# A change to a kernel

A Trainium2 kernel in Tile for eight cores. Each change is traced through the code before it is run; then its result is given, and at the end why.

## The inputs

From the reference program:

~~~python
kernel_name = 'mk_sandwich_d1_jaxref_r4_c7c149'
~~~

The reference program's inputs, by name, type and shape, before any split over the cores:

~~~text
L0_attn_x: bfloat16 [2, 4096, 256]
L0_attn_rms_w: bfloat16 [256]
L0_attn_W_in: bfloat16 [256, 1024]
L0_attn_conv_w: bfloat16 [512, 1, 4]
L0_attn_conv_b: bfloat16 [512]
L0_attn_W_x: bfloat16 [512, 544]
L0_attn_W_dt: bfloat16 [512, 512]
L0_attn_A_log: bfloat16 [512, 16]
L0_attn_W_out: bfloat16 [512, 256]
L0_ffn_router_w1: bfloat16 [256, 128]
L0_ffn_router_w2: bfloat16 [128, 16]
L0_ffn_w1: bfloat16 [16, 256, 512]
L0_ffn_w2: bfloat16 [16, 256, 512]
L0_ffn_w3: bfloat16 [16, 512, 256]
~~~

## The kernel

This version passes the check below. Parts that the changes do not touch are left out, as marked.

~~~python
import numpy as np
import concourse.bass as bass
from concourse import mybir
from concourse.kernels.custom_comms.mesh import tile_mesh_allgather_device, tile_mesh_alltoall_device
BF = mybir.dt.bfloat16
F = mybir.dt.float32
U32 = mybir.dt.uint32
AL = mybir.AluOpType
ACT = mybir.ActivationFunctionType
AX = mybir.AxisListType
ET = mybir.EngineType
G8 = [list(range(8))]
NS = [128, 256, 256, 256, 128]
OF = [0, 128, 384, 640, 896]
NP = len(NS)
EPS = 1e-5
HC_POOL = (2, 5)
def input_shard_spec():
    ax = ("core_a", "core_b", "hbm")
    return {"L0_ffn_w1": (ax, None, None), "L0_ffn_w2": (ax, None, None), "L0_ffn_w3": (ax, None, None)}
def _tables():
    p = np.arange(128)
    e, R, s = p // 64, (p // 8) % 8, p % 8
    b = R // 4
    L = p // 32
    same = (L[:, None] == L[None, :])
# ... lines 27 to 30 left out
    of, n = np.array(OF)[k], np.array(NS)[k]
# ... lines 32 to 45 left out
    for c in range(8):
        for R_ in range(8):
            for e_ in range(2):
                for mine in range(2):
                    pc[c, 8 + (R_ * 2 + e_) * 2 + mine] = (R_, e_) < (c, mine)
    return cst, mats, pc, tail
def kernel(tc, ins, outs):
    nc = tc.nc
    V, S, P, T = nc.vector, nc.scalar, nc.gpsimd, nc.tensor
    I = {k.replace("L0_attn_", "").replace("L0_ffn_", ""): v for k, v in ins.items()}
# ... lines 56 to 66 left out
    with tc.sbuf_pool(name="c", bufs=1) as C, tc.tile_pool(name="ps", bufs=1, space=bass.MemoryType.PSUM) as PS, \
         tc.tile_pool(name="dr", bufs=1, space=bass.MemoryType.DRAM) as D, \
         tc.sbuf_pool(name="sm", bufs=1) as SM:
        wpool = tc.sbuf_pool(name="w", bufs=1)
        W = wpool.__enter__()
        def mm(name="mm"):
            return PS.tile([128, 512], F, name=name, tag="mm", bufs=2)
        def mb(name="mb"):
            return PS.tile([128, 512], F, name=name, tag="mb", bufs=1)
        order = tc.manual_schedule(engines={ET.Pool, ET.SP, ET.DVE})
        order.__enter__()
        xa = C.tile([128, 8, 256], BF, name="xa")
        xh = C.tile([12, 2, 256], BF, name="xh")
        nc.sync.dma_start(xa[:, 0], xf[bass.ds(base1, 128), :])
        nc.sync.dma_start(xh[0:3, 0], xf[bass.ds(hoff, 3), :])
        mats = C.tile([128, 4, 128], F, name="mats")
        S.dma_start(mats[:], mats_d[:, :].rearrange("p (a m) -> p a m", a=4))
        ident, same, tri, spread = (mats[:, i, :] for i in range(4))
        wxf = W.tile([128, 4, 512], BF, name="wxf", tag="u", bufs=3)
        S.dma_start(wxf[:], I["W_x"][:, 0:512].rearrange("(j p) m -> p j m", p=128))
        win = C.tile([128, 2, 1024], BF, name="win")
        S.dma_start(win[:], I["W_in"][:, :].rearrange("(k p) m -> p k m", p=128))
        wdt = W.tile([128, 4, 512], BF, name="wdt", tag="u", bufs=3)
        S.dma_start(wdt[:], I["W_dt"][:, :].rearrange("(j p) m -> p j m", p=128))
        wbc = C.tile([128, 4, 32], BF, name="wbc")
        cw = C.tile([128, 4, 4], BF, name="cw")
        rmsw = C.tile([128, 2], BF, name="rmsw")
        nc.sync.dma_start(rmsw[:], I["rms_w"][:].rearrange("(k p) -> p k", p=128))
        pc = C.tile([128, 40], F, name="pc")
# ... lines 96 to 98 left out
        def piece_base(k):
            return (base1 if NS[k] == 128 else base2) + 4 * OF[k]
        def load_x(k):
            o, n = OF[k] // 128, NS[k]
            nc.sync.dma_start(xa[:, o:o + n // 128], xf[bass.ds(piece_base(k), n), :].rearrange("(h p) d -> p h d", p=128))
        cb = C.tile([128, 4], BF, name="cb")
        nc.sync.dma_start(cb[:], I["conv_b"][:].rearrange("(j p) -> p j", p=128))
        load_x(1)
        for k in range(1, NP):
            nc.sync.dma_start(xh[3 * k - 3:3 * k, 1], xf[bass.ds(piece_base(k) - 3, 3), :])
        nc.sync.dma_start(wbc[:], I["W_x"][:, 512:544].rearrange("(j p) m -> p j m", p=128))
        ala = C.tile([64, 16], BF, name="ala")
        for j in range(4):
            o = nc.sync.snap(pid * 16 + j * 128)
            nc.sync.dma_start(ala[16 * j:16 * j + 16, :], I["A_log"][:, :][bass.ds(o, 16), :])
        for k in range(2, NP):
            load_x(k)
        wout = C.tile([128, 4, 256], BF, name="wout")
        rw1 = C.tile([128, 2, 128], BF, name="rw1")
        rw2 = C.tile([128, 16], BF, name="rw2")
        cst = C.tile([128, 8], F, name="cst")
        tl = C.tile([128, 52], F, name="tl")
        rw1f = C.tile([128, 2, 128], F, name="rw1f")
        rw2f = C.tile([128, 16], F, name="rw2f")
        wpr = C.tile([128, 2, 4, 512], F, name="wpr")
        winf = C.tile([128, 2, 512], F, name="winf")
        cwb = W.tile([128, 512, 4], BF, name="cwb", tag="hc", bufs=3)
        S.dma_start(cwb[:], I["conv_w"][:, :, :].rearrange("c o k -> (o c k)").unsqueeze(0).to_broadcast([128, 2048]).rearrange("p (c k) -> p c k", k=4))
        def mkwpr():
            for kt in range(2):
                for t in range(4):
                    (V if t % 2 else P).tensor_tensor(wpr[:, kt, t, :], win[:, kt, 0:512], cwb[:, :, t], AL.mult)
                V.tensor_copy(winf[:, kt, :], win[:, kt, 512:1024])
        def late_loads():
            nc.sync.dma_start(wout[:], I["W_out"][:, :].rearrange("(j p) m -> p j m", p=128))
            nc.sync.dma_start(rw1[:], I["router_w1"][:, :].rearrange("(k p) m -> p k m", p=128))
            nc.sync.dma_start(rw2[:], I["router_w2"][:, :])
            nc.sync.dma_start(cst[:], cst_d[:, :])
            nc.sync.dma_start(tl[:], tail_d[:, :])
            P.tensor_copy(rw1f[:], rw1[:])
            P.tensor_copy(rw2f[:], rw2[:])
        negh = C.tile([128, 16], F, name="negh")
        V.memset(negh[:], -0.5)
        mv = C.tile([128, 10, 2], F, name="mv")
        V.memset(mv[:], 1.0)
        rr = C.tile([128, 10], F, name="rr")
        ss = C.tile([128, 10], F, name="ss")
        nm = C.tile([128, 10], F, name="nm")
        sel = C.tile([128, 2, 8, 128], BF, name="sel")
        sel1 = C.tile([64, 8, 8], F, name="sel1")
        nA = C.tile([128, 8], F, name="nA")
        ysel = C.tile([128, 8, 2, 128], BF, name="ysel")
        nmask = C.tile([128, 16], F, name="nmask")
        V.memset(sel[:], 0.0)
        V.memset(ysel[:], 0.0)
        P.memset(sel1[:], 1.0)
        P.affine_select(sel1[:], sel1[:], pattern=[[-8, 8], [-1, 8]], compare_op=AL.is_equal, fill=0.0, base=0, channel_multiplier=1)
        P.memset(nmask[:], 1.0)
        P.affine_select(nmask[:], nmask[:], pattern=[[-8, 16]], compare_op=AL.is_ge, fill=0.0, base=0, channel_multiplier=1)
        P.affine_select(nmask[:], nmask[:], pattern=[[8, 16]], compare_op=AL.is_ge, fill=0.0, base=7, channel_multiplier=-1)
        V.tensor_copy(sel[0:64, 0].rearrange("c j (n d) -> c j n d", d=8), sel1[:].unsqueeze(2).to_broadcast([64, 8, 16, 8]))
        identb = C.tile([128, 128], BF, name="identb")
        V.tensor_copy(identb[:], ident)
        V.tensor_copy(sel[64:128, 1], sel[0:64, 0])
        def bn(dst, src, n):
            st = SM.tile([128, 6], F, name="st", tag="st", bufs=6)
            V.bn_stats(st[:n], src)
            V.bn_aggr(dst, st[:n])
        def col(i):
            return i + 1 if i else 0
        va = SM.tile([128, 10], F, name="va")
        def scales(c0, n):
            v_, m_ = va[:, c0:c0 + n], mv[:, c0:c0 + n, 1]
            r_, s_ = rr[:, c0:c0 + n], ss[:, c0:c0 + n]
            V.tensor_scalar(v_, m_, EPS, None, AL.add)
            P.tensor_tensor(r_, v_, negh[:, 0:n], AL.pow)
            yield
            V.tensor_tensor(v_, r_, r_, AL.mult)
            V.tensor_tensor(v_, v_, m_, AL.mult)
            V.tensor_scalar(v_, v_, EPS, None, AL.add)
            P.tensor_tensor(v_, v_, negh[:, 0:n], AL.pow)
            yield
            V.tensor_tensor(s_, v_, r_, AL.mult)
            V.scalar_tensor_tensor(nm[:, c0:c0 + n], mv[:, c0:c0 + n, 0], -1.0, s_, AL.mult, AL.mult)
        cwf = C.tile([128, 4, 4], F, name="cwf")
        rmsf = C.tile([128, 2], F, name="rmsf")
        rmsm = C.tile([128, 2], F, name="rmsm")
        cbf = C.tile([128, 4], F, name="cbf")
        diag = C.tile([128, 4, 4, 128], BF, name="diag")
        def mkdiag(j):
            for t in range(4):
                V.tensor_scalar(diag[:, j, t, :], identb[:], cwf[:, j, t:t + 1], None, AL.mult)
        wxt = W.tile([128, 4, 512], BF, name="wxt", tag="u", bufs=3)
        for kt in range(4):
            pt = PS.tile([128, 512], BF, name="ptx", tag="dp", bufs=3)
            for j in range(4):
                T.transpose(pt[:, j * 128:j * 128 + 128], wxf[:, j, kt * 128:kt * 128 + 128], identb[:])
            S.copy(wxt[:, kt, :], pt[:])
        wc = C.tile([128, 4, 512], BF, name="wc")
        def mkwc(j):
            pt = PS.tile([128, 512], F, name="pwc", tag="dp", bufs=3)
            for kt in range(4):
                T.matmul(pt[:], wxt[:, kt, j * 128:j * 128 + 128], wdt[:, kt, :], start=(kt == 0), stop=(kt == 3))
            S.copy(wc[:, j, :], pt[:])
        bn(mv[:, 0, :], xa[:, 0, :], 128)
        bn(mv[0:3, 1, :], xh[0:3, 0], 3)
        g = scales(0, 2)
        next(g)
        V.tensor_copy(rmsf[:], rmsw[:])
        V.tensor_scalar(rmsm[:], rmsf[:], pc[:, 0:1], None, AL.mult)
        next(g)
        V.tensor_copy(cwf[:], cw[:])
        mkdiag(0)
        for _ in g:
            pass
        hal = C.tile([128, 2, 15], F, name="hal")
        def halo(w):
            n, p0 = (3, 0) if w == 0 else (12, 3)
            c = 1 if w == 0 else 9
            xnh = C.tile([12, 256], F, name=f"xnh{w}")
            V.tensor_scalar(xnh[:n], xh[0:n, w], mv[0:n, c, 0:1], ss[0:n, c:c + 1], AL.subtract, AL.mult)
            yield
            ph = mb("ph")
            for kt in range(2):
                T.transpose(ph[:, kt * 12:kt * 12 + n], xnh[:n, kt * 128:kt * 128 + 128], ident[0:n, 0:n])
            yield
            rm = rmsm if w == 0 else rmsf
            for kt in range(2):
                V.tensor_scalar(hal[:, kt, p0:p0 + n], ph[:, kt * 12:kt * 12 + n], rm[:, kt:kt + 1], None, AL.mult)
            yield
        def late_consts():
            pa = PS.tile([128, 8, 16], F, name="pa", tag="mb", bufs=1)
            for j in range(8):
                T.matmul(pa[:, j, :], sel[0:64, 0, j, :], ala[:], start=True, stop=True)
            am = C.tile([128, 8, 16], F, name="am")
            V.tensor_tensor(am[:], pa[:], nmask[:].unsqueeze(1).to_broadcast([128, 8, 16]), AL.mult)
            V.tensor_reduce(nA[:], am[:], AX.X, AL.add)
            pt = PS.tile([128, 8, 64], BF, name="pt", tag="mb", bufs=1)
            for j in range(8):
                T.transpose(pt[:, j, :], sel[0:64, 0, j, :], identb[0:64, 0:64])
            V.tensor_copy(ysel[:, :, 0, 0:64], pt[:])
            V.tensor_copy(ysel[:, :, 1, 64:128], pt[:])
        hlast = C.tile([128, 8, 2], BF, name="hlast")
        lg = C.tile([16, 1024], F, name="lg")
        xalld = D.tile([8192, 256], BF, name="xalld")
        outf = out[:, :, :].rearrange("b t d -> (b t) d")
        st_ = {}
        def front(k):
            n, i0 = NS[k], OF[k] // 128
            nt = n // 128
            first = k == 0
            xn = W.tile([128, nt, 256], F, name="xn", tag="xn", bufs=2)
            for h in range(nt):
                c = col(i0 + h)
                if first:
                    V.tensor_scalar(xn[:, h, :], xa[:, i0 + h, :], mv[:, c, 0:1], ss[:, c:c + 1], AL.subtract, AL.mult)
                else:
                    S.activation(xn[:, h, :], xa[:, i0 + h, :], ACT.Identity, bias=nm[:, c:c + 1], scale=ss[:, c:c + 1])
            yield
            xnT = mm("xnT")[:, 0:2 * n].rearrange("p (k t) -> p k t", k=2)
# ... lines 259 to 262 left out
            xs = W.tile([128, 4, n], F, name="xs", tag="xs", bufs=1)
            xsh = W.tile([128, 4, n], BF, name="xsh", tag="xsh", bufs=1)
            xsl = W.tile([128, 4, n], BF, name="xsl", tag="xsl", bufs=1)
            sres = W.tile([128, 4, n], F, name="sres", tag="sres", bufs=3)
            st_["sres", k] = sres
            both = W.tile([128, 2, 4, n], BF, name="both", tag="both", bufs=2)
            if not first:
                for _ in front2(k, n, xnT, xs, xsh, xsl, sres, both):
                    yield
                return
            xhi = W.tile([128, 2, n + 4], BF, name="xhi", tag="xhi", bufs=2)
            xlo = W.tile([128, 2, n + 4], BF, name="xlo", tag="xlo", bufs=2)
# ... lines 275 to 282 left out
            ph_ = W.tile([128, 4, n + 4], BF, name="xph", tag="x2", bufs=2)
            pl_ = W.tile([128, 4, n + 4], BF, name="xpl", tag="x2", bufs=2)
            def w_in(dst, j, lo, hi):
                m = 0
                for xx in (xhi, xlo):
                    for kt in range(2):
                        T.matmul(dst, win[:, kt, j * 128:j * 128 + 128], xx[:, kt, lo:hi], start=(m == 0), stop=(m == 3))
                        m += 1
            def pre(j):
                pm = mm("pm")
                w_in(pm[:, 0:n + 3], j, 0, n + 3)
                return pm
            def hi_(j, pm):
                S.copy(ph_[:, j, 0:n + 3], pm[:, 0:n + 3])
            def lo_(j, pm):
                V.tensor_tensor(pl_[:, j, 0:n + 3], pm[:, 0:n + 3], ph_[:, j, 0:n + 3], AL.subtract)
            def conv(jj):
                pm = mm("cv")
                for j2 in range(2):
                    j = jj * 2 + j2
                    m = 0
                    for xx in (ph_, pl_):
                        for t in range(4):
                            T.matmul(pm[:, j2 * n:j2 * n + n], diag[:, j, t, :], xx[:, j, t:t + n], start=(m == 0), stop=(m == 7))
                            m += 1
                return pm
            def silu(jj, pm):
                for j2 in range(2):
                    j = jj * 2 + j2
                    S.activation(xs[:, j, :], pm[:, j2 * n:j2 * n + n], ACT.Silu, bias=cbf[:, j:j + 1])
            def split(jj):
                j = slice(2 * jj, 2 * jj + 2)
                (V if first else P).tensor_tensor(xsl[:, j, :], xs[:, j, :], xsh[:, j, :], AL.subtract)
            def xshc(jj):
                j = slice(2 * jj, 2 * jj + 2)
                (V.tensor_copy if first else S.copy)(xsh[:, j, :], xs[:, j, :])
            def res(jj):
                pm = mm("rs")
                for j2 in range(2):
                    w_in(pm[:, j2 * n:j2 * n + n], 4 + jj * 2 + j2, 3, n + 3)
                return pm
            def res_act(jj, pm):
                S.activation(sres[:, jj * 2:jj * 2 + 2, :], pm[:, 0:2 * n].rearrange("p (a t) -> p a t", a=2), ACT.Silu)
            def dtm(jj):
                pm = mm("dt")
                for j2 in range(2):
                    j = jj * 2 + j2
                    m = 0
                    for xx in (xsh, xsl):
                        for kt in range(4):
                            T.matmul(pm[:, j2 * n:j2 * n + n], wc[:, kt, j * 128:j * 128 + 128], xx[:, kt, :], start=(m == 0), stop=(m == 7))
                            m += 1
                return pm
            def dta(jj, pm):
                S.activation(both[:, 0, jj * 2:jj * 2 + 2, :], pm[:, 0:2 * n].rearrange("p (a t) -> p a t", a=2), ACT.Softplus)
            def dtx(jj):
                V.tensor_tensor(both[:, 1, jj * 2:jj * 2 + 2, :], both[:, 0, jj * 2:jj * 2 + 2, :], xsh[:, jj * 2:jj * 2 + 2, :], AL.mult)
# ... lines 340 to 362 left out
            c1 = conv(1)
            r0 = None if first else res(0)
            yield
            silu(1, c1)
            if not first:
                res_act(0, r0)
                r1 = res(1)
            yield
            xshc(1)
            if not first:
                res_act(1, r1)
            yield
# ... lines 375 to 384 left out
            bc = W.tile([32, n], BF, name="bc", tag="bc", bufs=2)
# ... lines 386 to 389 left out
            bcd = D.tile([32, 8, n], BF, name=f"bcd{k}")
# ... lines 391 to 396 left out
            bd = D.tile([2, 64, 8, n], BF, name=f"bd{k}")
            tile_mesh_alltoall_device(tc, bd[:], both[:], "R (S a) q j t -> S q (j a) R t", replica_groups=G8, stream="a")
            st_[k] = (bd, bcd)
            yield
            if first:
# ... lines 402 to 406 left out
        def front2(k, n, xnT, xs, xsh, xsl, sres, both):
            xc = W.tile([128, 2, n + 4], F, name="xc", tag="xc", bufs=2)
            for kt in range(2):
                S.activation(xc[:, kt, 3:n + 3], xnT[:, kt, :], ACT.Copy, scale=rmsf[:, kt:kt + 1])
            V.tensor_copy(xc[:, :, 0:3], hal[:, :, 3 * k:3 * k + 3])
            yield
            cv = []
            for jj in range(2):
                pm = mm("cv")
                cv.append(pm)
                for j2 in range(2):
                    j = jj * 2 + j2
                    for th in range(2):
                        for t in (2 * th, 2 * th + 1):
                            for kt in range(2):
                                T.matmul(pm[:, j2 * n:j2 * n + n], wpr[:, kt, t, j * 128:j * 128 + 128], xc[:, kt, t:t + n],
                                         start=(t == 0 and kt == 0), stop=(t == 3 and kt == 1))
                        if n == 256 or th:
                            yield
            for j in range(4):
                S.activation(xs[:, j, :], cv[j // 2][:, (j % 2) * n:(j % 2) * n + n], ACT.Silu, bias=cbf[:, j:j + 1])
            yield
            for jj in range(2):
                S.copy(xsh[:, 2 * jj:2 * jj + 2, :], xs[:, 2 * jj:2 * jj + 2, :])
            yield
            yield
            for jj in range(2):
                j = slice(2 * jj, 2 * jj + 2)
                P.tensor_tensor(xsl[:, j, :], xs[:, j, :], xsh[:, j, :], AL.subtract)
            yield
            pb = mm("bcp")
            m = 0
            for xx in (xsh, xsl):
                for kt in range(4):
                    T.matmul(pb[0:32, 0:n], wbc[:, kt, :], xx[:, kt, :], start=(m == 0), stop=(m == 7))
                    m += 1
            def dtm(jj, pm, j2):
                j = jj * 2 + j2
                m = 0
                for xx in (xsh, xsl):
                    for kt in range(4):
                        T.matmul(pm[:, j2 * n:j2 * n + n], wc[:, kt, j * 128:j * 128 + 128], xx[:, kt, :], start=(m == 0), stop=(m == 7))
                        m += 1
            d = [mm("dt")]
            dtm(0, d[0], 0)
            dtm(0, d[0], 1)
            yield
            bc = W.tile([32, n], BF, name="bc", tag="bc", bufs=2)
            S.copy(bc[:], pb[0:32, 0:n])
            d.append(mm("dt"))
            dtm(1, d[1], 0)
            dtm(1, d[1], 1)
            yield
            bcd = D.tile([32, 8, n], BF, name=f"bcd{k}")
            tile_mesh_allgather_device(tc, bcd[:], bc[:], "R n t -> S n R t", replica_groups=G8, stream="a")
            for jj in range(2):
                S.activation(both[:, 0, jj * 2:jj * 2 + 2, :], d[jj][:, 0:2 * n].rearrange("p (a t) -> p a t", a=2), ACT.Softplus)
            yield
            for jj in range(2):
                V.tensor_tensor(both[:, 1, jj * 2:jj * 2 + 2, :], both[:, 0, jj * 2:jj * 2 + 2, :], xsh[:, jj * 2:jj * 2 + 2, :], AL.mult)
            yield
            bd = D.tile([2, 64, 8, n], BF, name=f"bd{k}")
            tile_mesh_alltoall_device(tc, bd[:], both[:], "R (S a) q j t -> S q (j a) R t", replica_groups=G8, stream="a")
            st_[k] = (bd, bcd)
            yield
            rs_ = []
            for jj in range(2):
                pm = mm("rs")
                rs_.append(pm)
                for j2 in range(2):
                    j = jj * 2 + j2
                    for kt in range(2):
                        T.matmul(pm[:, j2 * n:j2 * n + n], winf[:, kt, j * 128:j * 128 + 128], xc[:, kt, 3:n + 3], start=(kt == 0), stop=(kt == 1))
                yield
            for jj in range(2):
                S.activation(sres[:, jj * 2:jj * 2 + 2, :], rs_[jj][:, 0:2 * n].rearrange("p (a t) -> p a t", a=2), ACT.Silu)
            yield
        SL = [(k, j) for k in range(NP) for j in range(8)]
        dxs, us, aa, hhs, hcs, kk = {}, {}, {}, {}, {}, {}
        def loads(k):
            n = NS[k]
            bd, bcd = st_[k]
            bb = W.tile([128, 8 * n], BF, name="bb", tag="bb", bufs=2)
            cc = W.tile([128, 8 * n], BF, name="cc", tag="cc", bufs=2)
            dts = W.tile([128, 4 * n], BF, name="dts", tag="dts", bufs=2)
            for b in range(2):
                nc.sync.dma_start(dts[64 * b:64 * b + 64, :], bd[0, :, 4 * b:4 * b + 4].rearrange("c r t -> c (r t)"))
            nc.sync.dma_start(bb[:], bcd[0:16].rearrange("n r t -> n (r t)").unsqueeze(1).to_broadcast([16, 8, 8 * n]))
            kk[k] = (bb, cc, dts)
        def load_cc(k):
            n = NS[k]
            nc.sync.dma_start(kk[k][1][:], st_[k][1][16:32].rearrange("n r t -> n (r t)").unsqueeze(1).to_broadcast([16, 8, 8 * n]))
        def load_dx(s):
            k, j = s
            n = NS[k]
            if j == 0:
                loads(k)
            dx = W.tile([128, 8 * n], BF, name="dx", tag="dx", bufs=3)
            nc.sync.dma_start(dx[:], st_[k][0][1, 8 * j:8 * j + 8].rearrange("d r t -> d (r t)").unsqueeze(0).to_broadcast([16, 8, 8 * n]))
            dxs[s] = dx
            if j == 0:
                load_cc(k)
        def mul_u(s):
            k, j = s
            n = NS[k]
            u = W.tile([128, 8 * n], BF, name="u", tag="u", bufs=3)
            (V if s == (0, 0) else P).tensor_tensor(u[:], dxs[s][:], kk[k][0][:], AL.mult)
            us[s] = u
        def decay(s, b):
            k, j = s
            L = 4 * NS[k]
            a = W.tile([128, L], F, name="a", tag="a", bufs=4)
            for q in range(L // 512):
                dp = PS.tile([128, 512], F, name="dp", tag="dp", bufs=3)
                T.matmul(dp[:], sel[:, b, j, :], kk[k][2][:, q * 512:q * 512 + 512], start=True, stop=True)
                S.activation(a[:, q * 512:q * 512 + 512], dp[:], ACT.Exp, scale=nA[:, j:j + 1])
            aa[s, b] = a
        def scan(s, b):
            k, j = s
            L = 4 * NS[k]
            if b == 0:
                hhs[s] = W.tile([128, 2 * L], BF, name="hh", tag="hh", bufs=3)
            V.tensor_tensor_scan(hhs[s][:, b * L:b * L + L], aa[s, b][:], us[s][:, b * L:b * L + L],
                                 0.0 if k == 0 else hlast[:, j, b:b + 1], AL.mult, AL.add)
        def keep(s):
            k, j = s
            if k < NP - 1:
                V.tensor_copy(hlast[:, j, :], hhs[s][:].rearrange("p (b t) -> p b t", b=2)[:, :, 4 * NS[k] - 1])
        def mul_c(s):
            k, j = s
            hcs[s] = W.tile([128, 8 * NS[k]], BF, name="hc", tag="hc", bufs=3)
            (P if j in HC_POOL else V).tensor_tensor(hcs[s][:], hhs[s][:], kk[k][1][:], AL.mult)
        def outp(s):
            k, j = s
            L = 4 * NS[k]
            if j == 0:
                st_["yp", k] = [PS.tile([128, 512], F, name=f"yp{b}", tag=f"yp{b}", bufs=1) for b in range(2)]
            yp = st_["yp", k]
            nq = L // 512
            for b in range(2):
                for q in range(nq):
                    T.matmul(yp[b][:], ysel[:, j, q, :], hcs[s][:, b * L + q * 512:b * L + q * 512 + 512],
                             start=(j == 0 and q == 0), stop=(j == 7 and q == nq - 1))
        def ycopy(k):
            n = NS[k]
            y64 = W.tile([64, 8, n], F, name="y64", tag="y64", bufs=1)
            w = 512 // n
            for b in range(2):
                for q in range(4 * n // 512):
                    r = 4 * b + w * q
                    S.copy(y64[:, r:r + w, :], st_["yp", k][b][64 * q:64 * q + 64, :].rearrange("p (a t) -> p a t", a=w))
            st_["y64", k] = y64
        def ysend(k):
            n = NS[k]
            yr = W.tile([128, 4, n], F, name="yr", tag="yr", bufs=1)
            tile_mesh_alltoall_device(tc, yr[:], st_["y64", k][:], "R (j a) S t -> S (R a) j t", sizes={"j": 4}, replica_groups=G8, stream="b")
            st_["y", k] = yr
        def ln_rstd(src, tag):
            m2 = SM.tile([128, 2], F, name="m2", tag="m2" + tag, bufs=4)
            bn(m2[:], src, 128)
            r2 = SM.tile([128, 1], F, name="r2", tag="r2" + tag, bufs=4)
            V.tensor_scalar(r2[:], m2[:, 1:2], EPS, None, AL.add)
            P.tensor_tensor(r2[:], r2[:], negh[:, 0:1], AL.pow)
            return m2, r2
        copies = []
        def dump(k):
            n = NS[k]
            for b in range(2):
                r0 = 8 * OF[k] + 4 * b * n
                cp = nc.sync.dma_start(out[b, 4 * OF[k]:4 * OF[k] + 4 * n, :], xalld[r0:r0 + 4 * n, :])
                copies.append(cp)
        def back(k):
            n, i0 = NS[k], OF[k] // 128
            nt = n // 128
            last = k == NP - 1
            yr = st_["y", k]
            yg = W.tile([128, 4, n], BF, name="yg", tag="yg", bufs=1)
            (V if last else P).tensor_tensor(yg[:], yr[:], st_["sres", k][:], AL.mult)
            yield
            if not last:
                yield
                yield
                yield
            po = mb("po")
            for h in range(nt):
                for kt in range(4):
                    T.matmul(po[:, h * 256:h * 256 + 256], yg[:, kt, h * 128:h * 128 + 128], wout[:, kt, :], start=(kt == 0), stop=(kt == 3))
            yield
            if not last:
                yield
                yield
            o = W.tile([128, nt, 256], F, name="o", tag="o", bufs=1)
            m2 = SM.tile([128, 2, 2], F, name="m2b", tag="m2b", bufs=2)
            r2 = SM.tile([128, 2], F, name="r2b", tag="r2b", bufs=2)
            nb = SM.tile([128, 2], F, name="nbb", tag="nbb", bufs=2)
            for h in range(nt):
                c = col(i0 + h)
                V.scalar_tensor_tensor(o[:, h, :], xa[:, i0 + h, :], rr[:, c:c + 1], po[:, h * 256:h * 256 + 256], AL.mult, AL.add)
            yield
            def stats(src, m2, r2):
                for h in range(nt):
                    bn(m2[:, h, :], src[:, h, :], 128)
                V.tensor_scalar(r2[:, 0:nt], m2[:, 0:nt, 1], EPS, None, AL.add)
            def power(r2):
                P.tensor_tensor(r2[:, 0:nt], r2[:, 0:nt], negh[:, 0:nt], AL.pow)
            def norm(dst, src, m2, r2, nb):
                if last:
                    for h in range(nt):
                        V.tensor_scalar(dst[:, h, :], src[:, h, :], m2[:, h, 0:1], r2[:, h:h + 1], AL.subtract, AL.mult)
                    return
                V.scalar_tensor_tensor(nb[:, 0:nt], m2[:, 0:nt, 0], -1.0, r2[:, 0:nt], AL.mult, AL.mult)
                for h in range(nt):
                    S.activation(dst[:, h, :], src[:, h, :], ACT.Identity, bias=nb[:, h:h + 1], scale=r2[:, h:h + 1])
            stats(o, m2, r2)
            yield
            if not last:
                yield
            power(r2)
            yield
            x1 = W.tile([128, nt, 256], F, name="x1", tag="x1", bufs=1)
            norm(x1, o, m2, r2, nb)
            yield
            if not last:
                yield
                yield
            V.tensor_tensor(x1[:], x1[:], xa[:, i0:i0 + nt, :], AL.add)
            yield
            xb = W.tile([128, nt, 256], BF, name="xb", tag="xb", bufs=2)
            S.copy(xb[:], x1[:])
            m3 = SM.tile([128, 2, 2], F, name="m3b", tag="m3b", bufs=2)
            r3 = SM.tile([128, 2], F, name="r3b", tag="r3b", bufs=2)
            nb3 = SM.tile([128, 2], F, name="nb3", tag="nb3", bufs=2)
            stats(x1, m3, r3)
            yield
            if not last:
                yield
            power(r3)
            yield
            xr = xalld[8 * OF[k]:8 * OF[k] + 8 * n, :].rearrange("(r t) d -> r t d", r=8)
            tile_mesh_allgather_device(tc, xr, xb[:], "R p h d -> S R (h p) d", replica_groups=G8, stream="c")
            yield
            x2 = W.tile([128, nt, 256], F, name="x2", tag="o", bufs=1)
            norm(x2, x1, m3, r3, nb3)
            yield
            x1T = mb("x1T")[:, 0:2 * n].rearrange("p (k t) -> p k t", k=2)
            for h in range(nt):
                for kt in range(2):
                    T.transpose(x1T[:, kt, h * 128:h * 128 + 128], x2[:, h, kt * 128:kt * 128 + 128], ident)
            yield
            x1c = W.tile([128, 2, n], F, name="x1c", tag="o", bufs=1)
            (V.tensor_copy if last else S.copy)(x1c[:], x1T)
            yield
            pm = mb("pr")
            for kt in range(2):
                T.matmul(pm[:, 0:n], rw1f[:, kt, :], x1c[:, kt, :], start=(kt == 0), stop=(kt == 1))
            yield
            hd = W.tile([128, n], F, name="hd", tag="hd", bufs=1)
            S.activation(hd[:], pm[:, 0:n], ACT.Silu)
            yield
            pm = mb("pl")
            T.matmul(pm[0:16, 0:n], rw2f[:], hd[:], start=True, stop=True)
            yield
            (V.tensor_copy if last else S.copy)(lg[:, OF[k]:OF[k] + n], pm[0:16, 0:n])
            if not last:
                dump(k)
            yield
        def step(g, m=1):
            for _ in range(m):
                if g is not None and next(g, "end") == "end":
                    return None
            return g
        def drain(g):
            while g is not None:
                g = step(g)
        def stats_rest():
            for i in (1, 2):
                bn(mv[:, col(i), :], xa[:, i, :], 128)
            bn(mv[0:12, 9, :], xh[:, 1], 12)
            yield
            for i in range(3, 8):
                bn(mv[:, col(i), :], xa[:, i, :], 128)
            for _ in scales(2, 8):
                yield
            yield
            for _ in halo(1):
                yield
        h0 = halo(0)
        f0 = front(0)
        f0 = step(f0)
        h0 = step(h0)
        mkwc(0)
        f0 = step(f0)
        h0 = step(h0)
        V.tensor_copy(cbf[:], cb[:])
        h0 = step(h0)
        f0 = step(f0)
        f0 = step(f0)
        mkdiag(1)
        f0 = step(f0)
        mkwc(1)
        f0 = step(f0)
        mkdiag(2)
        f0 = step(f0)
        mkdiag(3)
        f0 = step(f0)
        mkwc(2)
        f0 = step(f0)
        f0 = step(f0)
        f0 = step(f0)
        f0 = step(f0)
        mkwc(3)
        sr = stats_rest()
        while 0 not in st_:
            f0 = step(f0)
            if f0 is not None:
                sr = step(sr)
        late_consts()
        mkwpr()
        S.activation(nA[:], nA[:], ACT.Exp)
        V.tensor_scalar(nA[:], nA[:], -1.0, None, AL.mult)
        drain(sr)
        load_dx(SL[0])
        load_dx(SL[1])
        load_dx(SL[2])
        drain(f0)
        fr, bk = front(1), None
        fr = step(fr, 8)
        mul_u(SL[0])
        mul_u(SL[1])
        decay(SL[0], 0)
        decay(SL[0], 1)
        late_loads()
        prev, delayed = None, []
        for g, s in enumerate(SL):
            k, j = s
            nxt = SL[g + 1] if g + 1 < len(SL) else None
            def chores(nf, nb):
                nonlocal fr, bk
                fr = step(fr, nf)
                bk = step(bk, nb)
            if j == 1 and k > 0:
                bk = back(k - 1)
            if g + 3 < len(SL):
                while SL[g + 3][1] == 0 and SL[g + 3][0] not in st_:
                    fr = step(fr)
                load_dx(SL[g + 3])
            if g + 2 < len(SL):
                mul_u(SL[g + 2])
            scan(s, 0)
            if nxt:
                decay(nxt, 0)
            chores(1, 1)
            ready = [t for t in delayed]
            delayed = []
            for t in ready:
                outp(t)
            if prev is not None:
                mul_c(prev)
                if prev[1] in HC_POOL:
                    delayed.append(prev)
                else:
                    outp(prev)
                if prev[1] == 7:
                    ycopy(prev[0])
            chores(1, 1)
            scan(s, 1)
            if nxt:
                decay(nxt, 1)
            chores(1, 1)
            keep(s)
            chores(1, 1)
            if j == 0 and k > 0:
                ysend(k - 1)
            prev = s
            if j == 7:
                drain(bk)
                bk = None
                drain(fr)
                fr = front(k + 2) if k + 2 < NP else None
        mul_c(prev)
        outp(prev)
        ycopy(NP - 1)
        ysend(NP - 1)
        drain(back(NP - 1))
        order.__exit__(None, None, None)
        wpool.__exit__(None, None, None)
        wpool = tc.sbuf_pool(name="w2", bufs=1, reuse_waits="tile")
        W = wpool.__enter__()
        w1 = W.tile([128, 2, 2, 512], BF, name="w1")
        w2 = W.tile([128, 2, 2, 512], BF, name="w2")
        w3 = W.tile([128, 2, 4, 256], BF, name="w3")
        lgd = D.tile([2, 8, 1024], F, name="lgd")
        tile_mesh_alltoall_device(tc, lgd[:], lg[:], "R (S e) t -> S e R t", replica_groups=G8, stream="a")
        lt = W.tile([128, 128], F, name="lt")
        nc.sync.dma_start(lt[:], lgd[:].rearrange("e r (s f) -> (e r s) f", s=8))
        dump(NP - 1)
        for e in range(2):
            nc.sync.dma_start(w1[:, e], I["w1"][e].rearrange("(k p) f -> p k f", p=128))
            nc.sync.dma_start(w2[:, e], I["w2"][e].rearrange("(k p) f -> p k f", p=128))
            nc.sync.dma_start(w3[:, e], I["w3"][e].rearrange("(k p) f -> p k f", p=128))
        dat = W.tile([128, 136], F, name="dat")
        idx = W.tile([128, 64], U32, name="idx")
        io = W.tile([128, 256], F, name="io")
        P.iota(io[:], pattern=[[1, 256]], base=0, channel_multiplier=0, allow_small_or_imprecise_dtypes=True)
        iop = W.tile([128, 2], F, name="iop")
        P.iota(iop[:], pattern=[[128, 2]], base=0, channel_multiplier=1, allow_small_or_imprecise_dtypes=True)
        V.tensor_copy(dat[:, 129:131], cst[:, 0:2])
        lsel, smask, lone = tl[:, 0:4], tl[:, 4:36], tl[0:64, 36:52].rearrange("p (l m) -> p l m", l=4)
        t64a = W.tile([4, 200], F, name="t64a")
        lws, ca = [lt], None
        cas = [W.tile([4, 256], F, name=f"ca{i}") for i in range(7)]
        def cut(i):
            V.max(t64a[:, 8 * i:8 * i + 8], ca)
            if i < 7:
                V.match_replace(cas[i][:], t64a[:, 8 * i:8 * i + 8], ca, -3.0e38)
                return cas[i][:]
        for i in range(8):
            V.max(dat[:, 8 * i:8 * i + 8], lws[i][:])
            if i == 0:
                rh = W.tile([128, 32, 8], F, name="rh")
# ... lines 827 to 831 left out
            if i < 7:
                lw = W.tile([128, 128], F, name=f"lw{i}")
# ... lines 834 to 840 left out
        m8 = W.tile([64, 4, 8], F, name="m8")
        for l in range(4):
            V.max(m8[:, l, :], pv[0:64, 32 * l:32 * l + 32])
        xr_ = W.tile([64, 4, 136], F, name="xr_")
# ... lines 845 to 859 left out
        t64 = W.tile([4, 64], F, name="t64")
# ... lines 861 to 866 left out
        thr = W.tile([128, 1], F, name="thr")
        V.tensor_copy(thr[:], ps_[:, 63:64])
        V.tensor_scalar(dat[:, 131:132], ps_[:, 0:1], -1.0, None, AL.mult)
        cnt = W.tile([128, 1], F, name="cnt")
        junk = W.tile([128, 64], F, name="junk")
        V.tensor_scalar(junk[:], dat[:, 0:64], thr[:], 0.0, AL.is_ge, AL.add, accum_out=cnt[:])
        ex = W.tile([128, 128], F, name="ex")
        zp = W.tile([128, 1], F, name="zp")
        S.activation(ex[:], lt[:], ACT.Exp, bias=dat[:, 131:132], accum_out=zp[:])
        se = W.tile([128, 1], F, name="se")
# ... lines 877 to 880 left out
        en = W.tile([128, 1], F, name="en")
        V.tensor_tensor(en[:], dat[:, 128:129], cnt[:], AL.add)
        V.tensor_tensor(en[:], en[:], cst[:, 3:4], AL.min)
        p1 = W.tile([128, 256], F, name="p1")
        t1 = W.tile([128, 256], F, name="t1")
# ... lines 886 to 889 left out
        rd = W.tile([128, 1], F, name="rd")
        V.scalar_tensor_tensor(rd[:], pz[:, 0:1], 1e-9, se[:], AL.mult, AL.add)
        V.reciprocal(dat[:, 132:133], rd[:])
        ids = W.tile([128, 2], F, name="ids")
        idg = W.tile([128, 2], U32, name="idg")
        ido = W.tile([128, 2], F, name="ido")
        wgt = W.tile([128, 2], F, name="wgt")
        xg = W.tile([128, 2, 256], BF, name="xg")
        for e in range(2):
            pg = mm("pg")
            T.matmul(pg[:, 0:133], p1[:, e * 128:e * 128 + 128], dat[:, 0:133], start=True, stop=True)
            rs = SM.tile([128, 4], F, name="rs", tag="rs", bufs=2)
            V.tensor_tensor(rs[:, 0:1], iop[:, e:e + 1], pg[:, 128:129], AL.subtract)
            j1 = SM.tile([128, 64], F, name="j1", tag="j1", bufs=2)
# ... lines 904 to 910 left out
            zz = SM.tile([128, 2], F, name="zz", tag="zz", bufs=2)
# ... lines 912 to 914 left out
        ids8 = W.tile([128, 8, 2], F, name="ids8")
        tile_mesh_allgather_device(tc, ids8[:], ids[:], "R p e -> S p R e", replica_groups=G8, stream="a")
        rows = W.tile([128, 2, 256], BF, name="rows")
        lns = [ln_rstd(xg[:, e, :], "c") for e in range(2)]
        xT, g1, g2, ga, gv = {}, {}, {}, {}, {}
        for e in range(2):
            m2, r2 = lns[e]
            xl = W.tile([128, 256], F, name="xl", tag="xl", bufs=2)
# ... lines 923 to 926 left out
            xT[e] = W.tile([128, 2, 128], BF, name="xT", tag="xT", bufs=2)
            S.copy(xT[e][:], pt[:, 0:256].rearrange("p (k t) -> p k t", k=2))
        for e in range(2):
            g1[e] = PS.tile([128, 512], F, name="g1", tag="dp", bufs=3)
            g2[e] = PS.tile([128, 512], F, name="g2", tag=f"yp{e}", bufs=1)
# ... lines 932 to 935 left out
            ga[e] = W.tile([128, 512], F, name="ga", tag="ga", bufs=2)
            S.activation(ga[e][:], g1[e][:], ACT.Silu)
            gv[e] = W.tile([128, 4, 128], BF, name="gv", tag="gv", bufs=2)
            V.tensor_tensor(gv[e][:].rearrange("p f t -> p (f t)"), ga[e][:], g2[e][:], AL.mult)
        pe = PS.tile([128, 512], F, name="pe", tag="dp", bufs=3)
# ... lines 941 to 944 left out
        rows8 = W.tile([128, 8, 2, 256], BF, name="rows8")
        tile_mesh_allgather_device(tc, rows8[:], rows[:], "R p e d -> S p R e d", replica_groups=G8, stream="a")
        idb = W.tile([128, 2, 128], F, name="idb")
# ... lines 948 to 951 left out
        idr = W.tile([128, 256], F, name="idr")
        V.tensor_copy(idr[:], pi[:, 0:256])
        pcb = W.tile([128, 32], BF, name="pcb")
        V.tensor_copy(pcb[:], pc[:, 8:40])
        mt = W.tile([128, 8, 2, 256], BF, name="mt")
# ... lines 957 to 968 left out
        iou = W.tile([128, 2], U32, name="iou")
        V.tensor_copy(iou[:], ido[:])
        ido8 = W.tile([128, 8, 2], U32, name="ido8")
        tile_mesh_allgather_device(tc, ido8[:], iou[:], "R p e -> S p R e", replica_groups=G8, stream="b")
        its = []
        for R in range(8):
            for e in range(2):
                it = W.tile([128, 1], U32, name=f"it{R}{e}")
                S.copy(it[:], ido8[:, R, e:e + 1])
                its.append(it)
        fin = [W.tile([128, 256], BF, name=f"fin{e}") for e in range(2)]
        scat = []
        for e in range(2):
# ... lines 982 to 988 left out
            cf = W.tile([128, 256], F, name="cf", tag="cf", bufs=2)
            V.tensor_scalar(cf[:], pf[:, 0:256], m2[:, 0:1], r2[:], AL.subtract, AL.mult)
            V.tensor_tensor(fin[e][:], cf[:], xg[:, e, :], AL.add)
            fin8 = W.tile([128, 8, 256], BF, name=f"fin8{e}")
            tile_mesh_allgather_device(tc, fin8[:], fin[e][:], "R p d -> S p R d", replica_groups=G8, stream="c" if e else "a")
            for R in range(8):
                sc = P.indirect_dma_start(out=outf, out_offset=bass.IndirectOffsetOnAxis(ap=its[R * 2 + e][:], axis=0), in_=fin8[:, R, :], in_offset=None,
# ... lines 996 to 998 left out
                for c_ in copies:
                    tc.add_manual_dep(sc.ins, c_.ins.name, mybir.DependencyInfo(mybir.DependencyClass.Sync, mybir.DependencyReason.DATA), reason="rows written before")
# ... lines 1001 to 1003 left out
~~~

## The check

Each version is built for the chip and then run in the instruction-level simulator with its race detector on. The run must end, and the outputs must be finite and agree with the reference within bounds. A version can fail by a data race, a semaphore race, a deadlock, NaN or inf, wrong values, a read of memory that it has not written, or a refusal by the build. The simulator fills memory that was never written with NaN and refuses most reads of bytes that still belong to an earlier tile. Tile gives a tile its slot at its first write; tiles of one tag take their slots in the order in which the code first writes them, while other ready work may be reordered; a deadlock over slots is found when the kernel is built.

## Change 1, to the kernel above

~~~diff
--- before.py
+++ after.py
@@ -127,8 +127,8 @@
         def mkwpr():
             for kt in range(2):
                 for t in range(4):
-                    (V if t % 2 else P).tensor_tensor(wpr[:, kt, t, :], win[:, kt, 0:512], cwb[:, :, t], AL.mult)
-                V.tensor_copy(winf[:, kt, :], win[:, kt, 512:1024])
+                    P.tensor_tensor(wpr[:, kt, t, :], win[:, kt, 0:512], cwb[:, :, t], AL.mult)
+                P.tensor_copy(winf[:, kt, :], win[:, kt, 512:1024])
         def late_loads():
             nc.sync.dma_start(wout[:], I["W_out"][:, :].rearrange("(j p) m -> p j m", p=128))
             nc.sync.dma_start(rw1[:], I["router_w1"][:, :].rearrange("(k p) m -> p k m", p=128))
@@ -165,7 +165,7 @@
             V.bn_stats(st[:n], src)
             V.bn_aggr(dst, st[:n])
         def col(i):
-            return i + 1 if i else 0
+            return i + 2 if i else 0
         va = SM.tile([128, 10], F, name="va")
         def scales(c0, n):
             v_, m_ = va[:, c0:c0 + n], mv[:, c0:c0 + n, 1]
@@ -214,7 +214,7 @@
         hal = C.tile([128, 2, 15], F, name="hal")
         def halo(w):
             n, p0 = (3, 0) if w == 0 else (12, 3)
-            c = 1 if w == 0 else 9
+            c = 1 if w == 0 else 2
             xnh = C.tile([12, 256], F, name=f"xnh{w}")
             V.tensor_scalar(xnh[:n], xh[0:n, w], mv[0:n, c, 0:1], ss[0:n, c:c + 1], AL.subtract, AL.mult)
             yield
@@ -433,7 +433,7 @@
             for jj in range(2):
                 j = slice(2 * jj, 2 * jj + 2)
                 P.tensor_tensor(xsl[:, j, :], xs[:, j, :], xsh[:, j, :], AL.subtract)
-            yield
+                yield
             pb = mm("bcp")
             m = 0
             for xx in (xsh, xsl):
@@ -595,6 +595,7 @@
             if not last:
                 yield
                 yield
+                yield
             o = W.tile([128, nt, 256], F, name="o", tag="o", bufs=1)
             m2 = SM.tile([128, 2, 2], F, name="m2b", tag="m2b", bufs=2)
             r2 = SM.tile([128, 2], F, name="r2b", tag="r2b", bufs=2)
@@ -623,6 +624,8 @@
                 yield
             power(r2)
             yield
+            if not last:
+                yield
             x1 = W.tile([128, nt, 256], F, name="x1", tag="x1", bufs=1)
             norm(x1, o, m2, r2, nb)
             yield
@@ -678,18 +681,20 @@
         def drain(g):
             while g is not None:
                 g = step(g)
-        def stats_rest():
+        def stats_next():
             for i in (1, 2):
                 bn(mv[:, col(i), :], xa[:, i, :], 128)
-            bn(mv[0:12, 9, :], xh[:, 1], 12)
-            yield
+            bn(mv[0:12, 2, :], xh[:, 1], 12)
+            for _ in scales(2, 3):
+                yield
+            yield
+            for _ in halo(1):
+                yield
+        def stats_rest():
             for i in range(3, 8):
                 bn(mv[:, col(i), :], xa[:, i, :], 128)
-            for _ in scales(2, 8):
-                yield
-            yield
-            for _ in halo(1):
-                yield
+            for _ in scales(5, 5):
+                pass
         h0 = halo(0)
         f0 = front(0)
         f0 = step(f0)
@@ -702,39 +707,46 @@
         f0 = step(f0)
         f0 = step(f0)
         mkdiag(1)
+        mkwpr()
         f0 = step(f0)
         mkwc(1)
+        sr = step(stats_next())
         f0 = step(f0)
         mkdiag(2)
         f0 = step(f0)
         mkdiag(3)
+        sr = step(sr)
         f0 = step(f0)
         mkwc(2)
         f0 = step(f0)
-        f0 = step(f0)
-        f0 = step(f0)
+        sr = step(sr)
+        f0 = step(f0)
+        sr = step(sr)
+        f0 = step(f0)
+        sr = step(sr)
         f0 = step(f0)
         mkwc(3)
-        sr = stats_rest()
+        drain(sr)
+        late_consts()
+        f0 = step(f0)
+        f0 = step(f0)
+        f0 = step(f0)
+        fr, bk = front(1), None
         while 0 not in st_:
             f0 = step(f0)
-            if f0 is not None:
-                sr = step(sr)
-        late_consts()
-        mkwpr()
+            fr = step(fr) if 0 not in st_ else fr
+        stats_rest()
         S.activation(nA[:], nA[:], ACT.Exp)
         V.tensor_scalar(nA[:], nA[:], -1.0, None, AL.mult)
-        drain(sr)
         load_dx(SL[0])
         load_dx(SL[1])
         load_dx(SL[2])
         drain(f0)
-        fr, bk = front(1), None
-        fr = step(fr, 8)
         mul_u(SL[0])
         mul_u(SL[1])
         decay(SL[0], 0)
         decay(SL[0], 1)
+        fr = step(fr, 4)
         late_loads()
         prev, delayed = None, []
         for g, s in enumerate(SL):
@@ -745,6 +757,7 @@
                 fr = step(fr, nf)
                 bk = step(bk, nb)
             if j == 1 and k > 0:
+                drain(bk)
                 bk = back(k - 1)
             if g + 3 < len(SL):
                 while SL[g + 3][1] == 0 and SL[g + 3][0] not in st_:
@@ -779,10 +792,9 @@
                 ysend(k - 1)
             prev = s
             if j == 7:
-                drain(bk)
-                bk = None
                 drain(fr)
                 fr = front(k + 2) if k + 2 < NP else None
+        drain(bk)
         mul_c(prev)
         outp(prev)
         ycopy(NP - 1)
~~~

### Trace

1. The hunks in order.
 - `mkwpr`: all eight products and both `winf` copies go to Pool. Touches `wpr`, `winf`, `win`, `cwb`.
 - `col`: tile i>0 uses column i+2. `halo`: window 1 uses column 2 instead of 9. Touches columns of `mv`, `ss`, `rr`, `nm`.
 - `front2`: a yield after each `xsl` half.
 - `back`: two extra yields when not last.
 - `stats_rest` is split into `stats_next` (columns 2 to 4 and halo 1) and a plain function (columns 5 to 9).
 - Prologue: `mkwpr`, halo 1 and `late_consts` come earlier; `front(1)` starts before `front(0)` has set `st_[0]`. Tags `mm`, `mb`, `xs`, `xc`.
 - Main loop: `drain(bk)` moves from j == 7 to j == 1, plus one after the loop.

2. Pool legality. `wpr`, `win`, `cwb` and `winf` are all SBUF tiles, so the Trainium skill's PSUM page, which bars GpSimd from PSUM, is not touched. Multiply and converting copy are ordinary Pool work here: `P.tensor_copy(rw1f[:], rw1[:])` casts bf16 to fp32 already. Different Pool instructions write different slices of `wpr`, and none reads another's output. `win` and `cwb` arrive by DMA, and Tile sets those waits. `cwb` holds one of three `hc` slots; its readers are now only Pool products traced well before the first `hcs`.

3. Column map by hand: tile 0 is column 0, halo 0 column 1, halo 1 column 2, tile 1 column 3, tile 2 column 4, tile 7 column 9. The tiles have ten columns, so 9 is in bounds. `scales(0, 2)` covers 0 and 1, `scales(2, 3)` covers 2 to 4, `scales(5, 5)` covers 5 to 9. All ten are covered once, and the `va` slices are disjoint. `bn(mv[0:12, 2, :], xh[:, 1], 12)` writes 12 partitions; the others hold 1.0 from `V.memset(mv[:], 1.0)`, so the power gets defined data.

4. Does a reader of a column run ahead of its writer? `front(1)` covers tiles 1 and 2 and reads `nm` and `ss` columns 3 and 4. `stats_next` writes them and is finished by `drain(sr)`, before `fr, bk = front(1), None`. Its yields are two in `scales`, one bare, three in `halo`; five steps plus the drain run them all. `front(2)` needs columns 5 and 6 and is created at k=0, j=7, after `stats_rest()`. `back` uses the same `col`. The readers all agree.

5. Halo data. `front2` for k=1 reads `hal[:, :, 3:6]`; `halo(1)` writes `hal[:, kt, 3:15]` from column 2 of `mv` and `ss`, and is drained before `front(1)` exists. `rmsf` and the `xh` loads are earlier still. `halo(1)` takes the single `mb` slot after `halo(0)`, whose last reader is a DVE op already traced. This closes.

6. `late_consts` earlier: it reads `sel`, `ala`, `nmask`, `identb` and writes `nA` and `ysel`. All are written or loaded earlier in the code, and `V.memset(ysel[:], 0.0)` precedes the partial copies. `pa` and `pt` take `mb` in turn after `ph`; each is read by DVE ops traced directly after the matmuls. The Exp and negation of `nA` come later, before `decay`.

7. Is `wpr` ready for `front(1)`? `mkwpr()` stands after `mkdiag(1)`, before any `front(1)` step. Pool order is then scales(0,2) power, products, scales(2,3) power. Scales(2,3) waits for the products in time only; they depend on DMAs alone, so no cycle.

8. The main question: can the interleaved `front(0)` and `front(1)` deadlock over `mm`, two slots? The manual order binds Pool, SP and DVE, not PE or ACT. Suppose `cv` tiles 0 and 1 of k=1 are written ahead of a later `dt` or `rs` tile of k=0. That tile waits for the `cv` release, whose readers are the ACT Silu writes into `xs`. `xs` has one slot, so those wait for the readers of `xs` of k=0, which are `xshc` and `split`.

9. Do these readers need the blocked tile? `dtm` reads `xsh` and `xsl`, so both precede `dt`; neither depends on a `dt` or `rs` tile. The Silu of k=1 may be traced later, but ACT is not held to code order. So `cv` frees, then `dt`, then `both` and the exchange proceed. The cycle does not form.

10. In-order engines in this overlap: the early DVE op of `front2` is the `hal` copy into `xc`, with two slots and none used before. The first Pool op of `front2` is the `xsl` subtraction. If traced early it waits for `xsl` of k=0, released by `dtm` and the bc matmuls, and these need only `mm` slots that ACT frees. `mul_u(SL[1])` on Pool waits for loads of k=0, not for k=1. Parts of `front(0)` (lines 340 to 362, 375 to 384, 402 to 406) are left out, so the exact step at which `st_[0]` appears cannot be fixed; the printed dependencies show no cycle at any step.

11. The moved `drain(bk)`. Yields of `back`, not last: 1 for `yg`, 3, 1 for `po`, 3, then `o`, stats, extra, power, extra, norm, 2, add, stats, extra, power, allgather, x2, x1T, x1c, pr, hd, pl, `lg`. That totals 28. The loop steps it 4 times per j over j = 1 to 7, also 28, so `dump(k)` is traced by the end of j=7. At j=0 the next step only ends it. So `back(k-1)` does not overlap `back(k)`, and `ysend(k)` at j=0 of k+1 finds `yr` already read. The drain after the loop covers k=4, ahead of `back(NP - 1)`.

12. Other tags: `sres` has three slots; `front(3)` starts after `back(0)` is fully traced. The `xsl` yield only shifts pacing, and `drain(fr)` at j == 7 and the `while SL[g + 3][1] == 0` loop still force `st_[k]`. No tile is added, so space is unchanged.

13. The riskiest new access is the `mm` sharing between the two fronts; it is closed by `S.activation(xs[:, j, :], cv[j // 2]...` on an engine free of the manual order, with `xs` of k=0 already consumed before `dt`. Values and sums are unchanged apart from the engine of the products. The forecast is a pass, with residual doubt on the slot order through the left-out lines of `front(0)`.

Verdict before the run: it passes the check (chance of passing: 77 in 100).

### Result

The version passed the check.

## Why change 1 passed

A near version deadlocked:

~~~text
concourse.bass_interp.DeadlockException: Deadlock detected!
Tile pa_442 (needed by I-443, InstMatmult from kernel.py::232) is waiting for a slot of tag 'mb' of pool 'ps' (bufs=1); all of that tag's slots are held by ph_416.
Tile dt_503 (needed by I-504, InstMatmult from kernel.py::333) is waiting for a slot of tag 'mm' of pool 'ps' (bufs=2); all of that tag's slots are held by bcp_471, dt_480.
If the tiles on a line above must be live at the same time, raise bufs= for their tag or give some of them another tag.
Core 0, ins I-444, InstMatmult from kernel.py::232 deadlocked waiting for instruction I-443, InstMatmult from kernel.py::232 to start in instruction I-444
[cut]
~~~

From that version to this one:

~~~diff
--- before.py
+++ after.py
@@ -727,6 +727,6 @@
         f0 = step(f0)
         mkwc(3)
+        drain(sr)
         late_consts()
-        drain(sr)
         f0 = step(f0)
         f0 = step(f0)
~~~

The easiest place to break was the single `mb` slot. `halo(1)` writes `ph` through `mb("ph")` and yields before the DVE copies into `hal` read it. `stats_next` has six yields: two in `scales(2, 3)`, one bare, three in `halo(1)`. The prologue steps `sr` five times, so it halts exactly with `ph` written and unread. `drain(sr)` then traces the `hal` copies before `late_consts()` asks `mb` for `pa`.

The near version has these two lines swapped. `pa` waits for the slot of `ph`; `ph` is released only after its `hal` copies; under `tc.manual_schedule` DVE keeps code order, so those copies stand behind the `am` product that reads `pa`. The message names this: `pa_442` waiting for `mb`, "held by ph_416". The `dt_503` line is likely a consequence of the stalled DVE.

The rule is from the code (`bufs=1`, DVE in the manual schedule) and the message. The kernel before change 1 also calls `late_consts()` before `drain(sr)`; what kept it safe is where `sr` stood by then, which depends on left-out lines of `front(0)`. Between the two fronts, `mm` held in this run.

On a chip. No chip run of this version is shown, and a pass in the simulator leaves that open.

The trace in hindsight. The forecast was right. Steps 4 to 6 touch the cause: step 4 counts the six yields correctly, and step 6 says "`pa` and `pt` take `mb` in turn after `ph`". Neither says that five steps leave `ph` unread, nor that `drain(sr)` standing before `late_consts()` releases it; step 4 places that drain only before `front(1)`. Step 13 calls the "`mm` sharing between the two fronts" the riskiest access; the near run shows it was the `mb` hand-over from `ph` to `pa`. The 28 yields and 28 loop steps of step 11 recount correctly. Steps 8 to 10 rested partly on left-out lines of `front(0)`; the pass settles their slot-order doubt for the build and simulator.

To carry over. When a stepped generator is re-paced around a tag with one slot and DVE is in manual order, count the yields to see whether it stops between a tile's write and its read, and check that it is drained, or stepped past that read, before the next tile of that tag is used.
